# A change to a kernel

A Trainium2 kernel in raw Bass. Each change is traced through the code before it is run; then its result is given, and at the end why.

## The inputs

From the reference program:

~~~python
kernel_name = 'mk_vit_tower_cls_d1_tok_img1024_r4_bb9454'
~~~

The reference program's inputs, by name, type and shape:

~~~text
x: float32 [32, 3, 256, 256]
cls_tok: float32 [1, 1, 256]
L0_tok_scharr: float32 [2, 1, 3, 3]
L0_attn_w_qkv: float32 [256, 768]
L0_attn_b_qkv: float32 [768]
L0_attn_w_out: float32 [256, 256]
L0_attn_b_out: float32 [256]
L0_ffn_clip_x: float32 [1]
L0_ffn_clip_down: float32 [1]
L0_ffn_w_gate: float32 [704, 256]
L0_ffn_w_up: float32 [704, 256]
L0_ffn_w_down: float32 [256, 704]
~~~

## The kernel

This version passes the check below. Parts that the changes do not touch are left out, as marked.

~~~python
import concourse.bass as bass
from concourse import mybir
from contextlib import ExitStack
import numpy as np
B, CH, IMG, D = 32, 3, 256, 256
T = IMG + 1
H, HD = 16, 16
I = 704
P = 128
QT = IMG // P
KC = D // P
KT = 3
KW = P
KEYS = [min(KW, T - KW * k) for k in range(KT)]
Q0 = [0] + [KW * k - 1 for k in range(1, KT)]
QN = [IMG - q for q in Q0]
QAT = [sum(QN[:k]) for k in range(KT)]
QEND = QAT[-1] + QN[-1]
Q_SLOT, K_SLOT = (0, 1, 2, 0, 1, 0), (0, 0, 0, 1, 1, 2)
NS = len(Q_SLOT)
SR = NS * HD
S1, S0 = 0, T
SD = S0 + 1 - (S1 + P + 1)
GB, GR = 8, IMG // 8
GK = GR + 2
GRAY = (0.2989, 0.587, 0.114)
EPS = 1e-5
NEG = -1e30
QMAX = 127.0
MAGIC = 1.5 * 2.0 ** 23
IT = (I + P - 1) // P
# ... lines 32 to 38 left out
def shape_constants():
# ... lines 40 to 43 left out
    for dy in range(3):
        for dx in range(3):
            for r in range(GR):
                c[gst_row(dx, r + dy), C_BAND + GR * dy + r] = 1.0
    return c
def head_at(i):
    return 8 * (i % 2) + i // 2
def vit_tower(nc, x, cls_tok, scharr, w_qkv, b_qkv, w_out, b_out, clip_x, clip_down,
# ... lines 52 to 58 left out
    with ctx:
        def sb(name, shape, dt=fp32):
            return ctx.enter_context(nc.sbuf_tensor(name, shape, dt))
        def sem(name):
            return ctx.enter_context(nc.semaphore(name))
        h2 = sb("h2", [P, B * QT, D])
        stat2 = sb("stat2", [P, 2, B * QT])
        colmax = sb("colmax", [P, B * QT + 1])
        tab = sb("tab", [P, C_END])
        ident = tab[:, C_ID:C_ID + P]
        half = sb("half", [P, QT])
        one = sb("one", [P, P])
# ... lines 71 to 73 left out
        kqr = sb("kqr", [P, 3 * KC * T])
        kx, kr = [kqr[:, KC * T * i:KC * T * (i + 1)].rearrange("p (c t) -> p c t", c=KC) for i in range(2)]
        qx = kqr[:, 2 * KC * T:2 * KC * T + KC * IMG].rearrange("p (c t) -> p c t", c=KC)
        wraw.append(kqr[:, 0:KC * I].rearrange("p (k i) -> p k i", k=KC))
        kpart_ = sb("kpart", [P, 3 * KC * T], bf16)
        qpart_ = sb("qpart", [P, 3 * KC * IMG], bf16)
        kpart = kpart_[:, :].rearrange("p (s c t) -> p s c t", s=3, c=KC)
        qpart = qpart_[:, :].rearrange("p (s c t) -> p s c t", s=3, c=KC)
        wgT, wuT = [w[:, 0:KC * I].rearrange("p (c i) -> p c i", c=KC) for w in (kpart_, qpart_)]
        qst_ = sb("qst0", [P, H, IMG], bf16)
        qst = [qst_[0:SR + 2, :, :]]
        wdT = qst_[:, 0:IT, :]
        wsc = [sb("wg_sc", [P, IT]), sb("wu_sc", [P, IT]), sb("wd_sc", [P, KC])]
        winv = [sb("wg_inv", [P, IT]), sb("wu_inv", [P, IT]), sb("wd_inv", [P, KC])]
        sdiag = sb("sdiag", [P, KC, P])
        clip = sb("clip", [P, 2])
        attention = ctx.enter_context(ExitStack())
        def sb(name, shape, dt=fp32):
            return attention.enter_context(nc.sbuf_tensor(name, shape, dt))
        ident_b = sb("ident_b", [P, P], bf16)
        mask_s = sb("mask_s", [P, QT, P], bf16)
        wqkv = sb("wqkv", [P, KC, 3 * D])
        wo_pad = sb("wo_pad", [P, 4, D])
        wo = sb("wo", [P, KC, D])
        bqk = sb("bqk", [P, 6])
        bq4 = sb("bq4", [P, KC])
        bv_row = sb("bv_row", [P, D])
        taps = sb("taps", [3 * GK, 2, 3])
        cw = sb("cw", [3 * GK, 2, GR])
        ccol = sb("ccol", [P, KC])
        kcls = sb("kcls", [P, 2, KC])
        vcls = sb("vcls", [1, D])
        cstat = sb("cstat", [1, 6 + 2])
        gray = sb("gray", [P, QT, IMG])
        gst = sb("gst", [3 * GK, GB, IMG])
        habs = sb("habs", [P, QT, 2, IMG])
        st1 = sb("st1", [P, QT, 6])
        ag1 = sb("ag1", [P, QT, 2])
        ve1 = sb("ve1", [P, QT])
        rs1 = sb("rs1", [P, QT])
        st2 = sb("st2", [P, QT, 6])
        ag2 = sb("ag2", [P, QT, 2])
        ve2 = sb("ve2", [P, QT])
        rs2 = sb("rs2", [P, QT])
        tick = sb("tick", [P, 4, QT])
        xhat = sb("xhat", [P, QT, D])
        x2 = sb("x2", [P, QT, D])
        edge = sb("edge", [P, QT, D])
        resid = sb("resid", [P, QT, D])
        xT = sb("xT", [P, KC, T])
        qr = sb("qr", [P, KC, IMG])
        kst = [sb(f"kst{i}", [SR + 2, H, T], bf16) for i in range(2)]
        qst.append(sb("qst1", [SR + 2, H, IMG], bf16))
        vaug = [sb(f"vaug{i}", [P, KT, H, 32]) for i in range(2)]
        mneg = sb("mneg", [P, QT, H])
        mpart = [sb(f"mpart{i}", [H // 2, 2, IMG], bf16) for i in range(2)]
        prob = sb("prob", [P, 2, 4, 512])
        yun = sb("yun", [P, 4, IMG])
        yn = sb("yn", [P, 4, IMG])
        den = sb("den", [P, 4 * 4 * IMG // P])
        def pb(name, shape):
            return attention.enter_context(nc.psum_tensor(name, shape, fp32))
        SX = pb("SX", [P, 2, 512])
        ST = pb("ST", [P, 2, 512])
        G = pb("G", [P, 2, 512])
        M = [pb(f"M{i}", [P, 512]) for i in range(2)]
        s_const = sem("s_const")
        s_wo = sem("s_wo")
        s_zero = sem("s_zero")
        s_init = sem("s_init")
        s_prep = sem("s_prep")
# ... lines 145 to 149 left out
        x_loaded = [sem(f"x_loaded{i}") for i in range(2)]
        gray_scaled = sem("gray_scaled")
        gray_step = sem("gray_step")
        gray_saved = sem("gray_saved")
        gst_loaded = sem("gst_loaded")
        conv_done = sem("conv_done")
        abs_done = sem("abs_done")
        ln1 = sem("ln1")
        rs1_done = sem("rs1_done")
        xhat_done = sem("xhat_done")
        xT_done = sem("xT_done")
        xT_ready = sem("xT_ready")
        k_done, q_done, v_done = sem("k_done"), sem("q_done"), sem("v_done")
        kx_ready, qx_ready = sem("kx_ready"), sem("qx_ready")
        v_ready = sem("v_ready")
        v_first, v_last = sem("v_first"), sem("v_last")
        k_rest, q_rest = sem("k_rest"), sem("q_rest")
        k_mid, q_mid = sem("k_mid"), sem("q_mid")
        k_low, q_low = sem("k_low"), sem("q_low")
        kst_loaded = [sem(f"kst_loaded{i}") for i in range(2)]
        qst_loaded = [sem(f"qst_loaded{i}") for i in range(2)]
        s_done = sem("s_done")
        max_done = sem("max_done")
        mT_done = sem("mT_done")
        msplit = sem("msplit")
        m_loaded = [sem(f"m_loaded{i}") for i in range(2)]
        sT_done = sem("sT_done")
        exp_done = sem("exp_done")
        sel_done = sem("sel_done")
        ticked = sem("ticked")
        pv_done = sem("pv_done")
        yun_ready = sem("yun_ready")
# ... lines 182 to 191 left out
        def wait(eng, s, b, per, k):
            if isinstance(b, int):
                if 0 <= b < B:
                    eng.wait_ge(s, b * per + k)
            else:
                eng.wait_ge(s, b * per + k)
        def wait2(eng, s, b, par, per):
            if not isinstance(b, int):
                eng.wait_ge(s[par], (b - par) * (per // 2) + per)
            elif 0 <= b < B:
                eng.wait_ge(s[par], per * (b // 2 + 1))
        def valid(b):
            return not isinstance(b, int) or 0 <= b < B
        LAST = 6
        HEAD, TAIL = 8, B - 2
        def pipeline(eng, step, head=HEAD, tail=TAIL, end=B + LAST):
            for n in range(head):
                step(n, n % 2)
            with eng.Fori(head // 2, tail // 2) as pair:
                for par in range(2):
                    step(pair * 2 + par, par)
            for n in range(tail, end):
                step(n, n % 2)
        def rows2(b):
            return slice(2 * b, 2 * b + 2) if isinstance(b, int) else bass.ds(b * 2, 2)
        w_loaded = sem("w_loaded")
        w_step = sem("w_step")
        w_pe, w_copied = sem("w_pe"), sem("w_copied")
        TW = [(w, k) for w in range(2) for k in range(IT)] + [(2, k) for k in range(KC)]
        def w_ready(w, k):
            return w * (1 + 2 * 2 + 2 * IT) + (1 + 2 * 2 if w < 2 else 1 + 2) + 2 * (k + 1)
        W_READY = w_ready(2, KC - 1) + KC
        FIN = B + LAST - 1
        N_CONST, N_WO, N_INIT = 24, 5, 5 + 2 * (2 + KT)
        block = attention.enter_context(nc.Block())
        @block.sync
        def _(sp):
            def const(dst, src, slow=False):
                sp.dma_start(dst, src, allow_slow_non_contiguous=slow).then_inc(s_const, 16)
            const(tab[:, :], table)
            wqk_raw = habs[:, :, :, :].rearrange("p t f w -> p t (f w)")
            const(wqk_raw, w_qkv.rearrange("(c p) n -> p c n", p=P)[:, :, 0:2 * D])
            const(wqkv[:, :, 2 * D:], w_qkv.rearrange("(c p) n -> p c n", p=P)[:, :, 2 * D:])
            const(wo[:, :, :], w_out.rearrange("(c p) n -> p c n", p=P))
            for c in range(2 * KC):
                const(bqk[:, c:c + 1], b_qkv[P * c:P * c + P].rearrange("(h d) -> d h", d=HD), slow=True)
            const(bqk[:, 2 * KC:], b_qkv[2 * D:].rearrange("(c p) -> p c", p=P), slow=True)
            const(bv_row[:, :], b_qkv[2 * D:3 * D].rearrange("(o n) -> o n", o=1).broadcast_to([P, D]))
            for dx in range(3):
                for f in range(2):
                    tap = scharr[f, 0, :, dx].rearrange("(o n) -> o n", o=1)
                    const(taps[GR * dx:GR * dx + GR, f, :], tap.broadcast_to([GR, 3]), slow=True)
                    const(taps[3 * GR + 2 * dx:3 * GR + 2 * dx + 2, f, :], tap.broadcast_to([2, 3]), slow=True)
            const(crow[:, 0, :], cls_tok[0, :, :])
            const(crow[:, 2, :], b_out.rearrange("(o n) -> o n", o=1))
            sp.wait_ge(s_init, 3)
            for j in range(4):
                first = P * (j % 2) + HD * (j // 2)
                sp.dma_start(wo_pad[32 * j:32 * j + HD, :, :],
                             w_out.rearrange("(c g e d) n -> c e d g n", c=KC, g=4, e=2)[j % 2, j // 2]
                             ).then_inc(s_wo, 16)
            sp.dma_start(wo_pad[HD:HD + 1, 0, :], b_out.rearrange("(o n) -> o n", o=1)).then_inc(s_wo, 16)
            zero = yn[:, 0, :]
            sp.dma_start(gray_dram[0:1, 0:IMG], zero[0:1, :]).then_inc(s_zero, 16)
            sp.dma_start(gray_dram[IMG + 1:IMG + 2, 0:IMG], zero[0:1, :]).then_inc(s_zero, 16)
            sp.dma_start(gray_dram[0:1, IMG:IMG + 2], zero[0:1, 0:2]).then_inc(s_zero, 16)
            sp.dma_start(gray_dram[IMG + 1:IMG + 2, IMG:IMG + 2], zero[0:1, 0:2]).then_inc(s_zero, 16)
            for col in (0, IMG + 1):
                for t in range(QT):
                    sp.dma_start(gray_dram[1 + P * t:1 + P * t + P, col:col + 1],
                                 zero[:, 0:1], allow_slow_non_contiguous=True).then_inc(s_zero, 16)
            sp.wait_ge(s_zero, 16 * 8)
            xv = x.rearrange("b c (t p) w -> b p c t w", p=P)
            def load_x(b, par):
                src = xv[b] if isinstance(b, int) else xv[bass.ds(b, 1)].rearrange("o p c t w -> (o p) c t w")
                for c in range(CH):
                    sp.dma_start(xin[par][:, c, :, :], src[:, c]).then_inc(x_loaded[par], 16)
            load_x(0, 0)
            def spread(dram):
                return dram.rearrange("j g t -> (j g t)").rearrange("(p f) -> p f", p=P)
            def max_rows(b, par, half_):
                if valid(b):
                    wait(sp, msplit, b, 4, 2 * half_ + 2)
                    for i in range(2):
                        sp.dma_start(qst[par][SR + i:SR + i + 1, 8 * half_:8 * half_ + 8, :],
                                     mpart[half_][:, i, :]).then_inc(m_loaded[half_], 16)
            def step(n, par):
                bW, bC, bP, bS, bT, bO = n - 1, n - 2, n - 3, n - 4, n - 5, n - 6
                odd = 1 - par
                max_rows(bT, odd, 1)
                if valid(bW):
                    wait(sp, gray_step, bW, 2, 2)
                    wait(sp, gst_loaded, bC, 96, 96)
                    for t in range(QT):
# ... lines 286 to 291 left out
                    wait(sp, gray_step, bW, 2, 2)
                    load_x(n + 1, odd)
                if valid(bO):
                    wait(sp, out_done, bO - 1, 1, 1)
                    wait(sp, rec_saved, bO, 16, 16)
                    for j in range(4):
                        sp.dma_start(yn[32 * j:32 * j + 32, :, :], rec_dram[j:j + 1].broadcast_to([32, 4, IMG])
                                     ).then_inc(rden_loaded, 16)
                if valid(bW):
                    wait(sp, gray_saved, bW, 32, 32)
                    wait(sp, conv_done, bC, 2, 2)
                    for dx in range(3):
                        for row, k, at in ((0, GR, GR * dx), (GR, 2, 3 * GR + 2 * dx)):
                            src = bass.AP(gray_dram.tensor, dx + row * (IMG + 2),
                                          [[IMG + 2, k], [GR * (IMG + 2), GB], [1, IMG]])
                            sp.dma_start(gst[at:at + k, :, :], src).then_inc(gst_loaded, 16)
                max_rows(bS, par, 0)
                if valid(bP):
                    wait(sp, sT_done, bT, 8, 8)
                    wait(sp, k_low, bP, 1, 1)
                    for s, i in enumerate(K_SLOT):
                        sp.dma_start(kst[odd][s:SR:NS, :, :], kpart[:, i, :, :]).then_inc(kst_loaded[odd], 16)
                if valid(bT):
                    wait(sp, yun_ready, bT, 2, 2)
                    for j in range(4):
                        sp.dma_start(den_dram[j:j + 1], yun[32 * j + HD:32 * j + HD + 1, :, :]
                                     ).then_inc(den_saved, 16)
                def query_rows(slots):
                    if valid(bP):
                        for s in slots:
                            sp.dma_start(qst[odd][s:SR:NS, :, :], qpart[:, Q_SLOT[s], :, :]
                                         ).then_inc(qst_loaded[odd], 16)
                wait(sp, q_low, bP, 1, 1)
# ... lines 325 to 339 left out
                                     ).then_inc(w_loaded, 16)
            pipeline(sp, step)
        @block.gpsimd
        def _(pool):
            count = [0]
            def fill(dst, value):
                nc.gpsimd.memset(dst, value).then_inc(s_init, 1)
                count[0] += 1
                pool.wait_ge(s_init, count[0])
            fill(yn[:, :, :], 0.0)
            fill(half[:, :], -0.5)
            fill(wo_pad[:, :, :], 0.0)
            fill(one[:, :], 1.0)
            fill(prob[:, :, :, :], 0.0)
            for i in range(2):
                fill(vaug[i][:, :, :, :], 0.0)
                for k in range(KT):
                    fill(vaug[i][0:KEYS[k], k, :, HD:HD + 1], 1.0)
                fill(kst[i][SR:SR + 2, :, :], 1.0)
            pool.wait_ge(s_cst, 3)
            nc.gpsimd.tensor_tensor(cstat[:, 7:8], cstat[:, 7:8], half[0:1, 0:1], ALU.pow).then_inc(s_crs, 1)
            def select(b, g):
                if valid(b):
                    wait(pool, ticked, b - 1, 4, g + 1)
                    wait(pool, exp_done, b, 8, 2 * g + 2)
                    nc.gpsimd.tensor_tensor(tick[:, g, :], half[:, :], half[:, :], ALU.add).then_inc(ticked, 1)
                    p = prob[:, g % 2, :, 0:2 * IMG].rearrange("p j (k q) -> p j k q", k=2)[:, :, :, 0:P - 1]
                    nc.gpsimd.affine_select(p, p, [[0, 4], [-1, 2], [1, P - 1]], ALU.is_ge, 0.0, base=1,
                                            channel_multiplier=-1).then_inc(sel_done, 1)
            def step(n, par):
                bC, bP, bS, bT, bO = n - 2, n - 3, n - 4, n - 5, n - 6
                select(bT, 1)
                if valid(bP):
                    wait(pool, kx_ready, bP, 4, 4)
                    wait(pool, k_low, bP - 1, 1, 1)
                    nc.gpsimd.tensor_tensor(kr[:, :, 1:T], kx[:, :, 1:T], kpart[:, 0, :, 1:T], ALU.subtract
                                            ).then_inc(k_rest, 1)
                select(bT, 2)
                if valid(bP):
                    wait(pool, k_mid, bP, 1, 1)
                    nc.gpsimd.tensor_tensor(kpart[:, 2, :, 1:T], kr[:, :, 1:T], kpart[:, 1, :, 1:T], ALU.subtract
# ... lines 381 to 394 left out
                select(bS, 0)
                if valid(bO):
                    wait(pool, ln2, bO, LN, LN)
                    wait(pool, x2_step, bO - 1, XS, XS)
                    nc.gpsimd.tensor_tensor(rs2[:, :], ve2[:, :], half[:, :], ALU.pow).then_inc(rs2_done, 1)
                if valid(n):
                    wait(pool, gray_scaled, n, 3, 3)
                    wait(pool, gray_saved, n - 1, 32, 32)
                    src = lambda c: xin[par][:, c, :, :]
                    nc.gpsimd.tensor_tensor(gray[:, :, :], src(0), src(1), ALU.add).then_inc(gray_step, 1)
                    wait(pool, gray_step, n, 2, 1)
                    nc.gpsimd.tensor_tensor(gray[:, :, :], gray[:, :, :], src(2), ALU.add).then_inc(gray_step, 1)
            pipeline(pool, step)
        @block.scalar
        def _(act):
# ... lines 410 to 416 stand in the diff
                    if valid(b):
                        g = u // 2
                        wait(act, sT_done, b, 8, u + 1)
                        if u % 2 == 0:
                            if g >= 2:
                                wait(act, pv_done, b, 4, g - 1)
                            else:
                                wait(act, pv_done, b - 1, 4, 3 + g)
                        nc.scalar.activation(prob[:, g % 2, 2 * (u % 2):2 * (u % 2) + 2, 0:QEND],
                                             ST[:, :, 0:QEND], ACT.Exp).then_inc(exp_done, 1)
                def keys(m):
                    if valid(bP):
                        wait(act, k_done, bP, 2, m + 1)
                        if m == 0:
                            wait(act, k_rest, bP - 1, 1, 1)
                            wait2(act, kst_loaded, bP - 1, par, 96)
                        bias = bqk[:, KC + m:KC + m + 1]
                        nc.scalar.activation(kpart[:, 0, m, 1:T], M[m][:, 0:IMG], ACT.Identity, bias=bias
                                             ).then_inc(kx_ready, 1)
                        nc.scalar.activation(kx[:, m, 1:T], M[m][:, 0:IMG], ACT.Identity, bias=bias
                                             ).then_inc(kx_ready, 1)
                def queries(m):
                    if valid(bP):
                        wait(act, q_done, bP, 2, m + 1)
                        if m == 0:
                            wait(act, q_rest, bP - 1, 1, 1)
                            wait2(act, qst_loaded, bP - 1, par, 96)
                        nc.scalar.activation(qpart[:, 0, m, :], M[0][:, 0:IMG], ACT.Identity,
                                             bias=bq4[:, m:m + 1], scale=HD ** -0.5).then_inc(qx_ready, 1)
                        nc.scalar.activation(qx[:, m, :], M[0][:, 0:IMG], ACT.Identity,
                                             bias=bq4[:, m:m + 1], scale=HD ** -0.5).then_inc(qx_ready, 1)
                def absolute(t):
                    if valid(bC):
# ... lines 450 to 452 left out
                        nc.scalar.activation(habs[:, t, :, :], M[1][:, :].rearrange("p (f w) -> p f w", f=2),
                                             ACT.Abs, scale=0.5).then_inc(abs_done, 1)
                def unnormalised(k):
                    if valid(bT):
                        wait(act, pv_done, bT, 4, 2 * k + 2)
# ... lines 458 to 470 left out
                if valid(bP):
                    wait(act, k_rest, bP, 1, 1)
                    nc.scalar.copy(kpart[:, 1, :, 1:T], kr[:, :, 1:T]).then_inc(k_mid, 1)
# ... lines 474 to 479 left out
                exponential(bS, 0)
                unnormalised(1)
                exponential(bS, 1)
                if valid(bC):
                    wait(act, xT_done, bC, 1, 1)
                    wait(act, v_done, bP, 1, 1)
                    xt = M[0][:, :].rearrange("p (c t) -> p c t", c=KC)
                    nc.scalar.copy(xT[:, :, 0:1], xt[:, :, IMG - 1:IMG])
                    nc.scalar.copy(xT[:, :, 1:T], xt).then_inc(xT_ready, 1)
                exponential(bS, 2)
                if valid(n):
                    wait2(act, x_loaded, n, par, 48)
# ... lines 492 to 497 left out
            for i, (w, k) in enumerate(TW):
# ... lines 499 to 503 left out
                else:
                    src = (SX, ST)[k]
                    nc.scalar.activation(wdT[:, 0:4, P * k:P * k + P],
                                         src[:, 0, :].rearrange("p (i o) -> p i o", o=P), ACT.Copy, bias=-MAGIC)
                    nc.scalar.activation(wdT[:, 4, P * k:P * k + P], src[:, 1, 0:P], ACT.Copy, bias=-MAGIC)
                    nc.scalar.activation(wdT[0:IW[-1], 5, P * k:P * k + P], src[0:IW[-1], 1, P:2 * P],
                                         ACT.Copy, bias=-MAGIC).then_inc(w_copied, 1)
        @block.vector
        def _(dve):
            dve.wait_ge(s_const, 16 * N_CONST)
            dve.wait_ge(s_init, N_INIT)
            wqk_raw = habs[:, :, :, :].rearrange("p t f w -> p t (f w)")
            for c in range(KC):
                for m in range(2 * KC):
                    last = nc.vector.tensor_copy(
                        wqkv[:, c, P * m:P * m + P].rearrange("p (d h) -> p d h", d=HD),
                        wqk_raw[:, c, P * m:P * m + P].rearrange("p (h d) -> p d h", d=HD))
            last.then_inc(s_prep, 1)
# ... lines 522 to 532 stand in the diff
                    else:
                        nc.vector.scalar_tensor_tensor(cw[:, f, :], band, taps[:, f, dy:dy + 1], cw[:, f, :],
                                                       ALU.mult, ALU.add).then_inc(s_prep, 1)
            nc.vector.bn_stats(cstat[:, 0:6], crow[:, 0, :]).then_inc(s_cst, 1)
            dve.wait_ge(s_cst, 1)
            nc.vector.bn_aggr(cstat[:, 6:8], cstat[:, 0:6]).then_inc(s_cst, 1)
            dve.wait_ge(s_cst, 2)
            nc.vector.tensor_scalar(cstat[:, 7:8], cstat[:, 7:8], EPS, None, ALU.add).then_inc(s_cst, 1)
            dve.wait_ge(s_crs, 1)
            nc.vector.tensor_scalar(crow[:, 1, :], crow[:, 0, :], cstat[:, 6:7], cstat[:, 7:8],
                                    ALU.subtract, ALU.mult).then_inc(s_cst, 1)
            dve.wait_ge(s_cpe, 1)
            nc.vector.tensor_copy(xT[:, :, 0], G[:, 0, 0:KC]).then_inc(s_cst, 1)
            dve.wait_ge(s_cpe, 2)
            nc.vector.tensor_tensor(ccol[:, :], G[:, 0, 4:4 + KC], bqk[:, 2 * KC:3 * KC], ALU.add).then_inc(s_cst, 1)
            nc.vector.tensor_tensor(kcls[:, 0, :], G[:, 0, 8:8 + KC], bqk[:, KC:2 * KC], ALU.add).then_inc(s_kcls, 1)
            nc.vector.tensor_tensor(vcls[:, :], G[0:1, 1, D:2 * D], bv_row[0:1, :], ALU.add).then_inc(s_kcls, 1)
# ... lines 550 to 556 left out
            nc.vector.tensor_tensor(kpart[:, 2, :, 0], kcls[:, 1, :], kpart[:, 1, :, 0], ALU.subtract
                                    ).then_inc(s_prep, 1)
            dve.wait_ge(s_cpe, 3)
            nc.vector.tensor_tensor(crow[:, 3, :], G[0:1, 1, 0:D], crow[:, 2, :], ALU.add).then_inc(s_cst, 1)
            dve.wait_ge(s_cst, 7)
            nc.vector.tensor_tensor(crow[:, 3, :], crow[:, 3, :], crow[:, 0, :], ALU.add).then_inc(s_cst, 1)
# ... lines 563 to 566 left out
            def maxima(b, u):
                if valid(b):
# ... lines 569 to 573 left out
                    nc.vector.tensor_reduce(mneg[:, 1, 2 * u:2 * u + 2], SX[:, :, S1:S1 + T], AX.X, ALU.max,
                                            negate=True).then_inc(max_done, 1)
            def split(b, half_):
                if valid(b):
# ... lines 578 to 580 left out
                    nc.vector.tensor_copy(hi, M[1][0:H // 2, 0:IMG]).then_inc(msplit, 1)
                    wait(dve, msplit, b, 4, 2 * half_ + 1)
                    nc.vector.tensor_tensor(lo, M[1][0:H // 2, 0:IMG], hi, ALU.subtract).then_inc(msplit, 1)
            def stats(b, rows, s, st, ag, ve, free):
                wait(dve, s, b, LN, 1)
                for t in range(QT):
# ... lines 587 to 589 left out
                for t in range(QT):
# ... lines 591 to 593 left out
                nc.vector.tensor_scalar(ve[:, :], ag[:, :, 1], EPS, None, ALU.add).then_inc(s, 2)
# ... lines 595 to 599 left out
            def quantise(w):
# ... lines 601 to 610 left out
                for k in range(n + (w < 2)):
                    r = slice(0, IW[k] if w < 2 else P)
                    go(nc.vector.tensor_scalar(wraw[w][r, k, :], wraw[w][r, k, :], winv[w][r, k:k + 1],
                                                       MAGIC, ALU.mult, ALU.add))
# ... lines 615 to 619 left out
            def step(n, par):
                bC, bP, bS, bT, bO = n - 2, n - 3, n - 4, n - 5, n - 6
                odd = 1 - par
                split(bT, 1)
                maxima(bS, 0)
# ... lines 625 to 629 left out
                maxima(bS, 1)
                maxima(bS, 2)
# ... lines 632 to 636 left out
                maxima(bS, 3)
                if valid(bC):
                    wait(dve, abs_done, bC, 2, 2)
                    wait(dve, xhat_done, bC - 1, 2, 2)
                    nc.vector.tensor_tensor(edge[:, :, :], habs[:, :, 0, :], habs[:, :, 1, :], ALU.add
                                            ).then_inc(ln1, 1)
                    stats(bC, edge, ln1, st1, ag1, ve1, lambda: wait(dve, rs1_done, bC - 1, 1, 1))
                split(bS, 0)
                maxima(bS, 4)
                if valid(bC):
                    wait(dve, rs1_done, bC, 1, 1)
                    wait(dve, xT_done, bC - 1, 1, 1)
                    for t in range(QT):
                        nc.vector.tensor_scalar(xhat[:, t, :], edge[:, t, :], ag1[:, t, 0:1], rs1[:, t:t + 1],
                                                ALU.subtract, ALU.mult).then_inc(xhat_done, 1)
                maxima(bS, 5)
                if valid(bO):
                    wait(dve, out_done, bO, 1, 1)
                    nc.vector.tensor_tensor(resid[:, :, :], h2[:, rows2(bO), :],
                                            M[0][:, :].rearrange("p (t d) -> p t d", t=QT), ALU.add
                                            ).then_inc(ln2, 1)
                maxima(bS, 6)
                if valid(bO):
                    stats(bO, resid, ln2, st2, ag2, ve2, lambda: wait(dve, rs2_done, bO - 1, 1, 1))
                if valid(bP):
                    wait(dve, v_done, bP, 1, 1)
                    wait(dve, pv_done, bT, 4, 4)
                    va = vaug[odd]
                    nc.vector.tensor_tensor(va[0:1, 2, :, 0:HD], M[1][0:1, 0:D].rearrange("p (h d) -> p h d", d=HD),
                                            bv_row[0:1, :].rearrange("p (h d) -> p h d", d=HD), ALU.add
                                            ).then_inc(v_last, 1)
                    for k in range(QT):
                        nc.vector.tensor_tensor(va[:, k, :, 0:HD],
                                                M[1][:, D * k:D * k + D].rearrange("p (h d) -> p h d", d=HD),
                                                bv_row[:, :].rearrange("p (h d) -> p h d", d=HD), ALU.add
                                                ).then_inc(v_first, 1)
                    wait(dve, v_first, bP, 2, 1)
                    nc.vector.tensor_copy(va[0:1, 0, :, 0:HD], vcls[:, :].rearrange("p (h d) -> p h d", d=HD)
                                          ).then_inc(v_ready, 1)
                maxima(bS, 7)
                if valid(bO):
                    wait(dve, rs2_done, bO, 1, 1)
                    for t in range(QT):
                        nc.vector.tensor_scalar(x2[:, t, :], resid[:, t, :], ag2[:, t, 0:1], rs2[:, t:t + 1],
                                                ALU.subtract, ALU.mult).then_inc(x2_step, 1)
                    wait(dve, x2_step, bO, XS, 2)
                    nc.vector.tensor_reduce(colmax[:, rows2(bO)], x2[:, :, :], AX.X, ALU.max,
                                            apply_absolute_value=True)
                    nc.vector.tensor_copy(stat2[:, 0, rows2(bO)], ag2[:, :, 0])
                    nc.vector.tensor_copy(stat2[:, 1, rows2(bO)], rs2[:, :]).then_inc(x2_step, 2)
                if isinstance(n, int) and n == FIN - 1:
                    dve.wait_ge(w_loaded, 16 * 7)
                    quantise(0)
            pipeline(dve, step)
        @block.tensor
        def _(pe):
            mm = nc.tensor.matmul
# ... lines 694 to 700 stand in the diff
            last.then_inc(s_cpe, 1)
            pe.wait_ge(s_cst, 5)
            for m in range(KC):
                for c in range(KC):
                    mm(G[:, 0, 4 + m:5 + m], wqkv[:, c, 2 * D + P * m:2 * D + P * m + P], xT[:, c, 0:1],
                       start=c == 0, stop=c == KC - 1)
            for m in range(KC):
                for c in range(KC):
                    mm(G[:, 0, 8 + m:9 + m], wqkv[:, c, D + P * m:D + P * m + P], xT[:, c, 0:1],
                       start=c == 0, stop=c == KC - 1)
            for c in range(KC):
                last = mm(G[0:1, 1, D:2 * D], xT[:, c, 0:1], wqkv[:, c, 2 * D:3 * D], start=c == 0, stop=c == KC - 1)
            last.then_inc(s_cpe, 1)
            pe.wait_ge(s_cst, 6)
            pe.wait_ge(s_kcls, 2)
            for m in range(KC):
# ... lines 717 to 723 stand in the diff
                    pe.wait_ge(w_step, w_ready(w, k))
                    if i >= 2:
                        pe.wait_ge(w_copied, i - 1)
                    if w < 2:
                        for c in range(KC):
                            last = nc.tensor.transpose(SX[:, i % 2, P * c:P * c + IW[k]],
                                                       wraw[w][0:IW[k], k, P * c:P * c + P], ident[0:IW[k], 0:IW[k]])
                    else:
                        if k == 0:
                            pe.wait_ge(w_copied, i)
                        for j in range(IT):
                            last = nc.tensor.transpose((SX, ST)[k][0:IW[j], j // 4, P * (j % 4):P * (j % 4) + P],
                                                       wraw[w][:, k, P * j:P * j + IW[j]], ident)
                    last.then_inc(w_pe, 1)
            def step(n, par):
                bC, bP, bS, bT, bO = n - 2, n - 3, n - 4, n - 5, n - 6
                odd = 1 - par
                ends = isinstance(n, int)
                def scores(u):
                    if valid(bS):
                        if u >= 1:
                            wait(pe, max_done, bS, 8, u)
                        else:
                            wait(pe, max_done, bS - 1, 8, 8)
                            wait2(pe, kst_loaded, bS, par, 96)
                            wait2(pe, qst_loaded, bS, par, 96)
                        for r in range(2):
                            for t, at, k in ((1, S1, T), (0, S0, P + 1)):
                                mm(SX[:, r, at:at + k], qst[par][0:SR, 2 * u + r, P * t:P * t + P],
                                   kst[par][0:SR, 2 * u + r, 0:k], start=t == 1, stop=False)
                            o = SX[:, r, S1 + P + 1:S1 + P + 1 + 2 * SD].rearrange("p (t k) -> p t k", t=2)[:, :, 0:P]
                            last = mm(o, ident_b[:, :], mask_s[:, :, :], start=False, stop=True)
                        last.then_inc(s_done, 1)
                def scores_t(b, par_, u):
                    if valid(b):
                        if u >= 1:
                            wait(pe, exp_done, b, 8, u)
                        else:
                            wait(pe, exp_done, b - 1, 8, 8)
                        if u % 4 == 0:
                            wait(pe, m_loaded[u // 4], b, 32, 32)
# ... lines 765 to 772 stand in the diff
                    if valid(b):
                        wait(pe, sel_done, b, 4, g + 1)
                        if g % 2 == 0:
                            wait(pe, yun_ready, b - 1, 2, g // 2 + 1)
                        if g == 0:
                            wait(pe, v_ready, b, 1, 1)
                            wait(pe, v_first, b, 2, 2)
# ... lines 780 to 787 stand in the diff
                    if valid(bC):
                        if t == 0:
                            wait(pe, gst_loaded, bC, 96, 96)
                            wait(pe, msplit, bT, 4, 4)
                            if ends:
                                wait(pe, v_ready, bS, 1, 1)
                                wait(pe, v_first, bS, 2, 2)
                                wait(pe, abs_done, bC - 1, 2, 2)
                        else:
                            wait(pe, kx_ready, bP, 4, 4)
                            if ends:
                                wait(pe, abs_done, bC, 2, 1)
                        for f in range(2):
                            for j in range(4):
                                last = mm(M[1][32 * j:32 * j + 32, IMG * f:IMG * f + IMG], cw[:, f, :],
                                          gst[:, 4 * t + j, :], start=True, stop=True)
                        last.then_inc(conv_done, 1)
                def keys(m):
                    if valid(bP):
# ... lines 807 to 812 left out
                        for c in range(KC):
                            last = mm(M[m][:, 0:IMG], wqkv[:, c, D + P * m:D + P * m + P], xT[:, c, 1:T],
                                      start=c == 0, stop=c == KC - 1)
                        last.then_inc(k_done, 1)
                def queries(m):
                    if valid(bP):
# ... lines 819 to 822 left out
                        for c in range(KC):
                            last = mm(M[0][:, 0:IMG], wqkv[:, c, P * m:P * m + P], xT[:, c, 1:T],
                                      start=c == 0, stop=c == KC - 1)
                        last.then_inc(q_done, 1)
                def values():
                    if valid(bP):
                        wait(pe, msplit, bS, 4, 2)
                        if ends:
                            wait(pe, abs_done, bC, 2, 2)
                        for k in range(QT):
                            for c in range(KC):
                                last = mm(M[1][:, D * k:D * k + D], xT[:, c, P * k:P * k + P], wqkv[:, c, 2 * D:3 * D],
                                          start=c == 0, stop=c == KC - 1)
                        last.then_inc(v_done, 1)
                def turn_max(half_):
                    if valid(bS):
                        wait(pe, max_done, bS, 8, 4 * half_ + 4)
# ... lines 840 to 844 left out
                        else:
                            wait(pe, v_ready, bP, 1, 1)
                            wait(pe, v_first, bP, 2, 2)
                            if ends:
                                wait(pe, msplit, bS, 4, 2)
                        for t in range(QT):
                            last = nc.tensor.transpose(M[1][0:H // 2, P * t:P * t + P],
                                                       mneg[:, t, 8 * half_:8 * half_ + 8], ident)
                        last.then_inc(mT_done, 1)
                def project(t):
                    if valid(bO):
# ... lines 856 to 860 left out
                        for g in range(4):
                            last = mm(M[0][:, D * t:D * t + D], yn[:, g, P * t:P * t + P], wo_pad[:, g, :],
                                      start=g == 0, stop=g == 3)
                        if t == QT - 1:
                            last.then_inc(out_done, 1)
                def transposes():
                    if valid(bC):
# ... lines 868 to 871 left out
                        for c in range(KC):
                            for t in range(QT):
                                last = nc.tensor.transpose(M[0][:, IMG * c + P * t:IMG * c + P * t + P],
# ... lines 875 to 899 left out
                scores_t(bS, par, 0)
# ... lines 901 to 903 left out
                scores_t(bS, par, 1)
# ... lines 905 to 907 left out
                scores_t(bS, par, 2)
                outputs(bS, par, 0)
# ... lines 910 to 913 left out
        def sb(name, shape, dt=fp32):
            return ctx.enter_context(nc.sbuf_tensor(name, shape, dt))
# ... lines 916 to 925 left out
        nbias = sb("nbias", [P, B * QT])
# ... lines 927 to 983 left out
        def _(sp):
# ... lines 985 to 1002 left out
            def load(n, par):
# ... lines 1004 to 1006 left out
                if on(m):
                    b = at2(m)
                    waitb(sp, oy_ready, m, 1, 1)
                    for i in range(2):
# ... lines 1011 to 1013 left out
                        sp.dma_start(dst[1:T].rearrange("(t p) d -> p t d", p=P),
                                     oy[par][:, QT * i:QT * i + QT, :]).then_inc(o_saved[par], 16)
# ... lines 1016 to 1022 left out
        def _(pool):
# ... lines 1024 to 1029 left out
            def add(n, par):
                if on(n - 2):
# ... lines 1032 to 1036 left out
                    nc.gpsimd.tensor_tensor(o, o, h2f[:, rows], ALU.add).then_inc(oy_ready, 1)
            pipe2(pool, add)
# ... lines 1039 to 1089 left out
        def _(dve):
# ... lines 1091 to 1096 left out
            go(w_step, nc.vector.tensor_scalar(sg[:, :], sg[:, :], 1.0, None, ALU.add))
# ... lines 1098 to 1104 left out
            go(c_step, nc.vector.tensor_scalar(cst2[:, 7:8], cst2[:, 7:8], EPS, None, ALU.add))
# ... lines 1106 to 1112 left out
            go(c_step, nc.vector.memset(colmax[:, B * QT:B * QT + 1], 0.0))
            go(w_step, nc.vector.tensor_reduce(colmax[0:NC, B * QT:B * QT + 1], ccls[:, :], AX.X, ALU.max,
# ... lines 1115 to 1124 left out
            go(c_step, nc.vector.tensor_scalar(ccls[:, :], ccls[:, :], ainv[0:NC, 0:1], MAGIC, ALU.mult, ALU.add))
# ... lines 1126 to 1136 left out
            def first(n, par):
# ... lines 1138 to 1149 left out
                if on(n):
                    waitb(dve, xnorm, n, TT, TT)
                    nc.vector.tensor_scalar(xn[par][:, :, :], xn[par][:, :, :], ainv[:, 0:1], MAGIC,
                                            ALU.mult, ALU.add).then_inc(xquant, 1)
# ... lines 1154 to 1177 left out
            for k in range(IT):
                last = nc.vector.tensor_scalar(hbc[0:IW[k], k, :], hbc[0:IW[k], k, :], hsc[0:IW[k], k:k + 1],
                                               MAGIC, ALU.mult, ALU.add)
# ... lines 1181 to 1187 left out
            go(c_step, nc.vector.tensor_tensor(hcls[:, :], hcls[:, :], ccls[:, :], ALU.add))
            def second(n, par):
                m = n - 1
                if on(m):
# ... lines 1192 to 1196 left out
                    for k in range(IT):
                        v = h[0:IW[k], k, :]
                        nc.vector.tensor_scalar(v, v, hsc[0:IW[k], k:k + 1], MAGIC, ALU.mult, ALU.add
# ... lines 1200 to 1218 left out
        def _(pe):
            mm = nc.tensor.matmul
            mm(GU[2][0:NC, 0, 0:D], one[0:1, 0:NC], crow[0:1, 3, :], start=True, stop=True).then_inc(c_pe, 1)
            for k in range(KC):
                last = mm(GU[2][:, 1, P * k:P * k + P], one[:, :], sdiag[:, k, :], start=True, stop=True)
# ... lines 1224 to 1229 left out
            def gate_up(k, g, u, x):
                for o, w in ((g, wgT), (u, wuT)):
                    for c in range(KC):
                        last = mm(o, w[:, c, P * k:P * k + IW[k]], x[:, c, :], start=c == 0, stop=c == KC - 1)
# ... lines 1234 to 1259 left out
            for k in range(IT):
                last = mm(XP[0:NC, 0, 0:D], hqc[0:IW[k], k, :], wdT[0:IW[k], k, :], start=k == 0, stop=k == IT - 1)
            last.then_inc(c_pe, 1)
            def second(n, par):
                b = n - 2
                if on(b):
                    waitb(pe, hq_ready, b, 1, 1)
                    for i in range(2):
                        waitb(pe, oscaled, b - 2, 2, i + 1)
                        for t in range(2):
                            for k in range(IT):
                                tok = P * (2 * i + t)
                                last = mm(GU[i][:, par, D * t:D * t + D], hq[par][0:IW[k], k, tok:tok + P],
# ... lines 1273 to 1275 left out
def kernel(x, cls_tok, L0_tok_scharr, L0_attn_w_qkv, L0_attn_b_qkv, L0_attn_w_out, L0_attn_b_out,
# ... lines 1277 to 1286 left out
    result = nc.dram_tensor("result", (B, T, D), mybir.dt.float32, kind="ExternalOutput").ap()
    vit_tower(nc, *args, result)
    return run_bass_kernel_spmd(nc, [arrays], core_ids=[0]).results[0]["result"]
~~~

## The check

Each version is built for the chip and then run in the instruction-level simulator with its race detector on. The run must end, and the outputs must be finite and agree with the reference within bounds. A version can fail by a data race, a semaphore race, a deadlock, NaN or inf, wrong values, a read of memory that it has not written, or a refusal by the build. The simulator fills memory that was never written with NaN and refuses most reads of bytes that still belong to an earlier tile.

## Change 1, to the kernel above

~~~diff
--- before.py
+++ after.py
@@ -410,7 +410,7 @@
             act.wait_ge(s_const, 16 * N_CONST)
             nc.scalar.mul(bq4[:, :], bqk[:, 0:KC], HD ** -0.5).then_inc(s_bq4, 1)
             act.wait_ge(s_bq4, 1)
-            act.wait_ge(s_prep, 12)
+            act.wait_ge(s_prep, 11)
             def step(n, par):
                 bC, bP, bS, bT = n - 2, n - 3, n - 4, n - 5
                 def exponential(b, u):
@@ -522,11 +522,10 @@
             nc.vector.tensor_copy(ident_b[:, :], ident).then_inc(s_prep, 1)
             for t in range(QT):
                 nc.vector.tensor_copy(mask_s[:, t, :], tab[:, C_MS:C_MS + P]).then_inc(s_prep, 1)
-            nc.vector.memset(ST[:, :, QEND - 1:QEND], 0.0).then_inc(s_prep, 1)
             for f in range(2):
                 for dy in range(3):
                     band = tab[0:3 * GK, C_BAND + GR * dy:C_BAND + GR * dy + GR]
-                    dve.wait_ge(s_prep, 5 + 3 * f + dy)
+                    dve.wait_ge(s_prep, 4 + 3 * f + dy)
                     if dy == 0:
                         nc.vector.tensor_scalar(cw[:, f, :], band, taps[:, f, dy:dy + 1], None, ALU.mult
                                                 ).then_inc(s_prep, 1)
@@ -694,7 +693,7 @@
             pe.wait_ge(s_const, 16 * N_CONST)
             pe.wait_ge(s_wo, 16 * N_WO)
             pe.wait_ge(s_init, N_INIT)
-            pe.wait_ge(s_prep, 11)
+            pe.wait_ge(s_prep, 10)
             pe.wait_ge(s_cst, 4)
             for c in range(KC):
                 last = mm(G[:, 0, c:c + 1], crow[:, 1, P * c:P * c + P], one[0:1, 0:1], start=True, stop=True)
@@ -717,7 +716,7 @@
                 last = mm(G[0:1, 1, 0:D], ccol[:, m:m + 1], wo[:, m, :], start=m == 0, stop=m == KC - 1)
             last.then_inc(s_cpe, 1)
             pe.wait_ge(s_cst, 8)
-            pe.wait_ge(s_prep, 12)
+            pe.wait_ge(s_prep, 11)
             def turn(tiles):
                 for i in tiles:
                     w, k = TW[i]
@@ -765,8 +764,8 @@
                         for r in range(2):
                             i = 2 * u + r
                             for k in range(KT):
-                                last = mm(ST[0:KEYS[k], r, QAT[k]:QAT[k] + QN[k]],
-                                          kst[par_][:, i, KW * k:KW * k + KEYS[k]], qst[par_][:, i, Q0[k]:IMG],
+                                keys_ = kst[par_][:, i, KW * k:KW * k + KW] if k < QT else kst[par_][:, i, T - 1:T - 1 - KW:-1]
+                                last = mm(ST[:, r, QAT[k]:QAT[k] + QN[k]], keys_, qst[par_][:, i, Q0[k]:IMG],
                                           start=True, stop=True)
                         last.then_inc(sT_done, 1)
                 def outputs(b, par_, g):
@@ -780,8 +779,8 @@
                         for k in range(KT):
                             for j in range(4):
                                 o = G[32 * j:32 * j + 32, g // 2, IMG * (g % 2) + Q0[k]:IMG * (g % 2) + IMG]
-                                last = mm(o, vaug[par_][0:KEYS[k], k, head_at(4 * g + j), :],
-                                          prob[0:KEYS[k], g % 2, j, QAT[k]:QAT[k] + QN[k]],
+                                last = mm(o, vaug[par_][:, k, head_at(4 * g + j), :],
+                                          prob[:, g % 2, j, QAT[k]:QAT[k] + QN[k]],
                                           start=k == 0, stop=k == KT - 1)
                         last.then_inc(pv_done, 1)
                 def edges(t):
~~~

### Trace

1. The diff in order.
 - ACT: `act.wait_ge(s_prep, 12)` becomes 11.
 - DVE: `memset(ST[:, :, QEND - 1:QEND], 0.0)` and its `s_prep` increment go; the tap loop waits on `4 + 3 * f + dy`.
 - PE prologue: the `s_prep` wait 11 becomes 10.
 - PE before `turn`: the `s_prep` wait 12 becomes 11.
 - `scores_t`: the stationary operand for k=2 becomes a reversed run of 128 `kst` columns, and every k writes `ST[:, r, ...]` on all partitions.
 - `outputs`: `vaug` and `prob` are read on all 128 partitions for every k.

2. Constants. T=257, KW=128, KEYS=[128,128,1]. Q0=[0,127,255], QN=[256,129,1], QAT=[0,256,385], QEND=386. For k=0 and k=1 KEYS is 128, so their new slices equal the old ones. Only k=2, a single column 385 of each ST bank, differs.

3. Semaphore `s_prep`. The visible DVE increments in the old code are `wqkv` copy 1, `ident_b` 1, `mask_s` 2, memset 1, six `cw` steps, and `kpart[:, 2, :, 0]` 1. They total 12, which matches the old final wait, so no hidden line supplies another increment below 12. The new totals are 4 before the loop, 10 after it, 11 at the end. The loop waits run 4,5,6 for f=0 and 7,8,9 for f=1. At (0,0) the value is 4; at (1,2) nine increments have come. PE waits 10 for all `cw`, and both PE and ACT wait 11 for the class key split. The meaning of each wait is preserved, and the single producer is DVE. Lines 550 to 556 are left out; the count shows no `s_prep` increment in them. A stale wait there is not shown.

4. Did the memset carry an ordering for anything else? It wrote ST from DVE, and PE waited past it. With it gone, the first access to ST in the printed code is PE's `scores_t`. No printed DVE instruction touches ST during attention, so there is one writer, PE, and one reader, ACT. No order is lost.

5. Who now writes column 385 on partitions 1 to 127 before ACT reads `ST[:, :, 0:QEND]`? The k=2 slice is `T - 1:T - 1 - KW:-1`, that is 256 down to 129, the stop being 128, exclusive. That is 128 columns and stays within 0..256; the stop does not go negative. The stationary operand has K=98 rows (SR+2=96+2) and M=128, and the moving operand `qst[..., 255:256]` has K=98 and N=1. The output `ST[:, r, 385:386]` is [128,1], inside one 2 KiB bank. Columns 0..255 by k=0, 256..384 by k=1 and 385 by k=2 cover the whole read on every partition. The never-written read that the memset prevented is closed by this output.

6. Is a step of -1 on the stationary operand legal? The Trainium skill's TensorE page gives fast weight load a column-step range from -1,023 to 1,024, so a negative column step is a known form of the operand. Its dim 0 still steps one partition row. The element offset is within the row, and bf16 alignment is 2 bytes. How the builder turns a negative slice into an access pattern is not shown; nothing printed forbids it.

7. Flags in the bank. All three matmuls of one r use `start=True, stop=True` in one bank. The k=2 one now clears bits over four quadrants rather than one. The Trainium skill's PSUM page says that such a start clears bits and not data, and the k=0 and k=1 outputs are already complete and never added to. Their values remain.

8. Are the bytes read from `kst` written? Columns 129..256 of rows 0..95 come from the `kst_loaded` DMAs, whose source is `kpart[:, i, :, :]` over all T. Rows 96 and 97 come from `fill(kst[i][SR:SR + 2, :, :], 1.0)`. The k=1 matmul already reads columns 128..255 under the same waits, and the old k=2 read column 256. The next load into the buffer waits for `sT_done` at 8. This holds for b=0, a loop trip and b=31 alike, as only columns within the tile changed.

9. What values stand in `prob` column 385, partitions 1..127? Partition p holds exp of the score of key 256-p against query row 255, less that row's maximum, brought in through the ones rows. Could exp overflow because such a key is masked and left out of the maximum? Row 255 is token 256. In `scores`, t=1 writes keys 0..256 at S1=0, and the mask is added at offset 129, keys 129..256, with p=127 the last query. The causal layout Q0 = KW*k-1 makes key 256 visible from query 255, so this last row sees every key. Thus the maximum covers keys 129..256 and exp is about 1 at most. The values are finite, though nonzero where the old code had exp(0)=1.

10. Does `outputs` then add a wrong contribution? For k=2 it contracts 128 partitions: `vaug[par_][:, 2, head, :]` against `prob[:, g % 2, j, 385:386]`. Pool fills the whole of `vaug[i]` with 0.0, then 1.0 only on `vaug[i][0:KEYS[k], k, :, HD:HD + 1]`, partition 0 for k=2. DVE writes only `va[0:1, 2, :, 0:HD]`. Its k loop is `range(QT)`, so slots 0 and 1, and the class copy targets slot 0. Partitions 1..127 of slot 2 stay zero for both buffers throughout. Zero times a finite value adds nothing, neither to the 16 value columns nor to the denominator column HD. Partition 0 pairs key 256 with value token 256, since the reversal starts at 256. The order of keys is right where it matters.

11. Ordering of these wider reads. The zero fill is before `pe.wait_ge(s_init, N_INIT)`, where N_INIT = 5 + 2·5 = 15 covers all fills. PE's `prob` read waits on `sel_done`, which Pool raises after `exp_done` reaches 2g+2, both halves of the group; partitions 1..127 of other columns were already read so. ACT rewrites `prob` only after `pv_done`, which is incremented on the last matmul of the group. The select touches columns 0..126 and 256..382 only, so column 385 is not altered.

12. WAR on ST: ACT reads column 385 on all partitions as before. PE's wider write for unit u waits `exp_done` at u, and for u=0 the previous image's 8. Both r banks are covered by the one activation. No bank conflict arises.

13. The later weight turn in ST: wdT reads bank 0 for j=0..3 at 128 rows, j=4, and `src[0:IW[-1], 1, P:2 * P]` with 64 rows. Each is written by a transpose first; the memset column is not needed there.

14. Weighing. The riskiest new access is the 128-row contraction for k=2, closed by `fill(vaug[i][:, :, :, :], 0.0)` together with the full maximum of row 255. The residual doubt is the reversed slice at build. No printed line leads to a race, a hang or a wrong value, so a pass is expected.

Verdict before the run: it passes the check (chance of passing: 86 in 100).

### Result

The version was refused by the build.

~~~text
AssertionError: matmul: the stationary operand (lhsT) lowers to [[4112, 98], [-1, 128]], whose free dimension has a negative step; the compiler back end reads the stationary operand back to front, so lhsT cannot be reversed (the compiler back end: "RHS AP cannot have negative stride")
  line 910, in _: pipeline(pe, step)
  line 209, in pipeline: step(n, n % 2)
  line 899, in step: scores_t(bS, par, 0)
  line 768, in scores_t: last = mm(ST[:, r, QAT[k]:QAT[k] + QN[k]], keys_, qst[par_][:, i, Q0[k]:IMG],
~~~

## Trying a fix

The build refuses the stationary operand of the k=2 matmul in `scores_t`. Its pattern [[4112, 98], [-1, 128]] is H * T = 4112 elements per partition over SR + 2 = 98 rows, then 128 columns at step -1. That is `T - 1:T - 1 - KW:-1`, keys 256 down to 129, from the `keys_` line that the change added. This repair writes column 385 on all 128 partitions with finite, bounded scores, yet leaves key 256 on partition 0, where `vaug` slot 2 holds its value row. An ascending run 129..256 alone puts key 256 on partition 127. Moving the value row would touch left-out lines, so one further matmul rewrites partition 0 from key 256. The other matmuls printed have no reversed operand.

~~~diff
--- before.py
+++ after.py
@@ -765,7 +765,9 @@
                             i = 2 * u + r
                             for k in range(KT):
-                                keys_ = kst[par_][:, i, KW * k:KW * k + KW] if k < QT else kst[par_][:, i, T - 1:T - 1 - KW:-1]
-                                last = mm(ST[:, r, QAT[k]:QAT[k] + QN[k]], keys_, qst[par_][:, i, Q0[k]:IMG],
-                                          start=True, stop=True)
+                                at = min(KW * k, T - KW)
+                                mm(ST[:, r, QAT[k]:QAT[k] + QN[k]], kst[par_][:, i, at:at + KW],
+                                   qst[par_][:, i, Q0[k]:IMG], start=True, stop=True)
+                            last = mm(ST[0:KEYS[-1], r, QAT[-1]:QEND], kst[par_][:, i, T - KEYS[-1]:T],
+                                      qst[par_][:, i, Q0[-1]:IMG], start=True, stop=True)
                         last.then_inc(sT_done, 1)
                 def outputs(b, par_, g):
~~~

The starts become 0, 128 and 129, all ascending and inside T = 257. The last matmul overwrites partition 0 of column 385 with key 256; queue order places it after the wide write, and `sT_done` follows it. The stale partitions hold scores under the row maximum and meet zero rows of `vaug`. No count changes. The new risk is two complete groups writing one element without a read between them, or a left-out `s_prep` wait; both look small. Chance of passing: 89 in 100.

The patched version passed the check.

The run confirms that an ascending operand builds and that the outputs agree with the reference within bounds; the patched version was not run on a chip. The patch removes the refused operand and keeps the memset out and the 128-partition reads. It gives up the single k=2 matmul, adding 16 matmuls per image. "Stale partitions" in the forecast is false: each unit writes them anew. That moving the value row "would touch left-out lines" is a guess.

## Why change 1 failed

The message states the rule that decides the case: a matmul's stationary operand may not step backwards along its free dimension, because the compiler back end reads it back to front. Before the change, the k=2 operand was `kst[par_][:, i, KW * k:KW * k + KEYS[k]]`, a single column, so no order of keys arose, and the memset supplied the other partitions of the ST column.

On a chip. The build refuses this version, so no program exists and nothing reaches a chip.

The trace in hindsight. Step 6 went wrong. It put the right question, whether a step of -1 is legal on the stationary operand, and answered it from the column-step range of fast weight load. That range says when fast weight load is on; it does not say that the builder accepts a negative step in `lhsT`. The step then closed on "nothing printed forbids it", the absence of a rule. The one reversed slice in the printed matmuls was the place to doubt.

Step 14 named that slice as the residual doubt, yet ranked the `vaug` contraction as the riskiest access. Steps 3, 5 and 10 recount correctly: 12 and 11 increments, columns 256 to 129, zero rows in `vaug`. The patched version keeps the lowered counts and the 128-row contraction and passed, though with the keys of partitions 1 to 127 in ascending order.

To carry over. When a change reverses a matmul's stationary operand, check the builder's rule for a negative free-dimension step on `lhsT`; a step range quoted for fast weight load does not settle it.
